# A change to a kernel

A Trainium2 kernel in raw Bass. Each change is traced through the code before it is run; then its result is given, and at the end why.

## The inputs

From the reference program:

~~~python
kernel_name = 'mk_gnn_ffn_d2_gnn_r32_1cc710'
~~~

The reference program's inputs, by name, type and shape:

~~~text
x: float32 [3125, 256]
src: int32 [50000]
dst: int32 [50000]
edge_weight: float32 [50000]
L0_gnn_weight: float32 [256, 256]
L0_gnn_bias: float32 [256]
L0_ffn_W_gat: float32 [256, 16]
L0_ffn_att_src: float32 [4, 4]
L0_ffn_att_dst: float32 [4, 4]
L0_ffn_b_gat: float32 [16]
L0_ffn_ln_gamma: float32 [16]
L0_ffn_ln_beta: float32 [16]
L0_ffn_W1: float32 [4, 256, 512]
L0_ffn_b1: float32 [4, 512]
L0_ffn_W2: float32 [4, 512, 256]
L0_ffn_b2: float32 [4, 256]
L0_ffn_edge_index: int32 [2, 32768]
L1_gnn_W1: float32 [256, 256]
L1_gnn_as1: float32 [4, 64]
L1_gnn_ad1: float32 [4, 64]
L1_gnn_b1: float32 [256]
L1_gnn_W2: float32 [256, 256]
L1_gnn_as2: float32 [4, 64]
L1_gnn_ad2: float32 [4, 64]
L1_gnn_b2: float32 [256]
L1_gnn_WN: float32 [256, 256]
L1_gnn_asN: float32 [4, 64]
L1_gnn_adN: float32 [4, 64]
L1_gnn_bN: float32 [256]
L1_ffn_Wr: float32 [256, 8]
L1_ffn_br: float32 [8]
L1_ffn_W1: float32 [8, 256, 512]
L1_ffn_b1: float32 [8, 512]
L1_ffn_W2: float32 [8, 512, 256]
L1_ffn_b2: float32 [8, 256]
L1_ffn_gamma: float32 [256]
L1_ffn_beta: float32 [256]
~~~

## The kernel

This version passes the check below. Parts that the changes do not touch are left out, as marked.

~~~python
from contextlib import ExitStack
import concourse.bass as bass
from concourse import mybir
P = 128
N = 3125
D = 256
E = 50000
EG = 32768
NT = (N + P - 1) // P
LAST = N - (NT - 1) * P
F = 512
WORK = 17476
PERM = 5
ALONE = 5
COPIES = 4
GN = 5
HEADS = 4
QD = 4
GROUP = 32
DB = 32
STEP = 2.0 ** 50
NS = 4 * NT
# ... lines 23 to 30 left out
AX = mybir.AxisListType
# ... lines 32 to 34 left out
I32 = mybir.dt.int32
# ... lines 36 to 41 left out
class Chain:
    def __init__(self, eng, sem):
        self.eng, self.sem, self.n, self.base, self.i, self.per = eng, sem, 0, 0, None, 0
    def enter(self, i, per):
        self.i, self.per, self.base, self.n = i, per, self.base + self.n, 0
    def leave(self, trips):
        assert self.n == self.per, (self.n, self.per)
        self.i, self.base, self.n = None, self.base + self.per * trips, 0
    def next(self, ins):
        ins.then_inc(self.sem, 1)
        self.n += 1
        at = self.base + self.n
        self.eng.wait_ge(self.sem, at if self.i is None else self.i * self.per + at)
def setup(nc, block, m, x_in):
    made, zeroed, iotas = m.sem("const_made"), m.sem("x_zeroed"), m.sem("iota_made")
    steps, prefixed = m.sem("setup_steps"), m.sem("setup_prefixed")
# ... lines 58 to 102 left out
    for k, at, n in blocks:
        ins = nc.tensor.transpose(m.psum[1][0:n, k * P:(k + 1) * P], hi[:, at:at + n], m.ident[:, :])
    ins.then_inc(turned, 1)
    for g in range(groups):
        hots = m.rank_hot[g % 2]
# ... lines 108 to 126 left out
    width = len(blocks) * P
    keys = m.rank_keys[:, 0:width]
    ps_before, ps_total, ps_own = m.psum[0][:, 0:NT], m.psum[0][:, 64:64 + NT], m.psum[0][:, 128:128 + NT]
    total, add, total_i = small
    def mark(g, b):
        ins = nc.vector.tensor_scalar(m.rank_hot[g % 2][:, b, 0:width], keys, float(g * NT + b), None, ALU.is_equal)
# ... lines 133 to 136 left out
    for k, at, n in blocks:
        ins = nc.vector.tensor_copy(keys[0:n, k * P:(k + 1) * P], m.psum[1][0:n, k * P:(k + 1) * P])
    chain.next(ins)
    for slot in slots:
        ins = nc.vector.memset(slot, 0.0)
# ... lines 142 to 144 left out
        at = slice(g * NT, (g + 1) * NT)
# ... lines 146 to 174 left out
    loaded, cleared, rec_filled = (m.sem(f"{name}_{s}") for s in ("loaded", "cleared", "recfilled"))
    steps, spans, spanned, passed, brought = (m.sem(f"{name}_{s}") for s in ("steps", "spans", "spanned", "passed", "brought"))
    keyed, turned, hot, owned, ends, sums, counted, taken = (
        m.sem(f"{name}_{s}") for s in ("keyed", "turned", "hot", "owned", "ends", "sums", "counted", "taken"))
    key, hi, val = m.sort_key[:, 0:fc], m.sort_hi[:, 0:fc], m.sort_val[:, 0:fc]
    w, lo_i, place = m.sort_w[:, 0:fc], m.sort_lo[:, 0:fc], m.sort_place[:, 0:fc]
    small = m.sort_small
    own, total, nchunk, cend, add = (small[:, k, 0:NT] for k in range(5))
    total_i = m.sort_small_i[:, :]
    slots = m.sort_hi2[:, 0:fc], m.sort_row_f[:, 0:fc]
    span, ps_span = m.fine_span, m.psum[1][:, 0:P]
    past, ps_bucket = m.work[0:NT, 0:ncol], m.psum[2][:, 0:ncol]
# ... lines 187 to 217 left out
        chain = Chain(dve, steps)
# ... lines 219 to 247 left out
    def __init__(self, m, name, key, val, key_in, val_in):
        self.loaded, self.cleared = m.sem(f"{name}_loaded"), m.sem(f"{name}_cleared")
        self.edges = key_in.shape[0]
        self.fc = columns_for(self.edges)
        self.key, self.val = key[:, 0:self.fc], val[:, 0:self.fc]
        self.parts = (self.key, key_in), (self.val, val_in)
# ... lines 254 to 267 left out
    steps, spans, spanned, hots, summed = (m.sem(f"{name}_{s}") for s in ("steps", "spans", "spanned", "hots", "summed"))
    keyed, turned_in, hot, owned, ends, sums, counted, taken = (
        m.sem(f"{name}_{s}") for s in ("keyed", "turnedin", "hot", "owned", "ends", "sums", "counted", "taken"))
    key, hi, val = keys.key, m.sort_hi[:, 0:fc], keys.val
    lo_i, place, slot = m.sort_lo[:, 0:fc], m.sort_place[:, 0:fc], m.sort_w[:, 0:fc]
    row, valid = m.sort_row[:, 0:fc], m.sort_hi2[:, 0:fc]
    small = m.fine_small
    own, nchunk, cend = small[:, 0, :], small[:, 1, :], small[:, 2, :]
    total, add = (small[:, 3 + k, 0:NT] for k in range(2))
    total_i = m.fine_small_i[:, 0:NT]
    slots = slot, m.sort_row_f[:, 0:fc]
# ... lines 279 to 293 left out
        chain = Chain(dve, steps)
# ... lines 295 to 304 left out
        to_row, to_col, high, low = (record[:, k, :] for k in range(4))
# ... lines 306 to 323 left out
        last = cend[:, NS - 1:NS]
# ... lines 325 to 333 left out
    return sum(1 for g in range(f + 1) if scaled_by_act(g))
def turn_edges(nc, block, m, name, record, rec):
    built, scaled, moved, steps = (m.sem(f"{name}_{s}") for s in ("built", "scaled", "moved", "steps"))
    ps = [m.psum[k][:, 0:NCS] for k in range(3)]
    ring = m.turned_ring
    RS = len(ring)
# ... lines 340 to 365 left out
        chain = Chain(dve, steps)
# ... lines 367 to 379 left out
    to_row, to_col, high, low = (record[:, k, :] for k in range(4))
    ps = [m.psum[6][:, 0:ncol], m.psum[7][:, 0:ncol]]
    col_hot = [m.perm_col[s][:, 0:ncol] for s in range(PERM)]
    row_hot = m.perm_row
# ... lines 384 to 430 left out
def merge_edges(nc, block, m, name, edges, rec_dram, rec, index, ranked, unpack):
    ncol = NCS
    steps, back = m.sem(f"{name}_steps"), m.sem(f"{name}_back")
    parts = m.work[:, 0:COPIES * 3 * ncol].rearrange("p (k c) -> p k c", k=COPIES)
    @block.sync
    def _(sp):
        sp.wait_ge(ranked, 1)
        for k in range(COPIES):
            sp.wait_ge(m.scatter_sent[k], 16 * ((columns_for(edges) - TURNED) // COPIES))
            sp.dma_start(parts[:, k, :], rec_dram[k][0:P * ncol, :].rearrange("(p c) k -> p (c k)", p=P)).then_inc(back, 16)
    @block.vector
    def _(dve):
        chain = Chain(dve, steps)
        unpack(dve)
        dve.wait_ge(back, 16 * COPIES)
        nc.vector.tensor_tensor(parts[:, 0, :], parts[:, 0, :], parts[:, 1, :], ALU.add)
        chain.next(nc.vector.tensor_tensor(parts[:, 2, :], parts[:, 2, :], parts[:, 3, :], ALU.add))
        chain.next(nc.vector.tensor_tensor(rec, rec, parts[:, 0, :], ALU.add))
        chain.next(nc.vector.tensor_tensor(rec, rec, parts[:, 2, :], ALU.add))
        low = rec.rearrange("p (c k) -> p c k", k=3)[:, :, 0]
# ... lines 451 to 457 stand in the diff
        self.m, self.src, self.dst = m, src, dst
    def sums(self, nc, chain, g):
        at = slice(g * GN, (g + 1) * GN)
        chain.next(nc.vector.tensor_reduce(self.mean[:, at], self.src[:, at, :], AX.X, ALU.add))
        nc.vector.tensor_scalar(self.mean[:, at], self.mean[:, at], -1.0 / D, None, ALU.mult).then_inc(self.summed, 1)
    def squares(self, nc, act, g):
# ... lines 464 to 470 stand in the diff
        nc.scalar.activation(self.std[:, at], self.var[:, at], ACT.Sqrt, scale=1.0 / D, bias=self.m.eps[:, 0:1]).then_inc(self.squared, 1)
    def scale(self, nc, dve, chain, g):
        at = slice(g * GN, (g + 1) * GN)
        dve.wait_ge(self.squared, g + 1)
        chain.next(nc.vector.reciprocal(self.std[:, at], self.std[:, at]))
        for t in range(g * GN, (g + 1) * GN):
            ins = nc.vector.tensor_scalar(self.dst[:, t, :], self.src[:, t, :], self.mean[:, t:t + 1], self.std[:, t:t + 1], ALU.add, ALU.mult)
        ins.then_inc(self.done, 1)
def norm_rows(nc, block, m, norm, loaded=None):
# ... lines 480 to 482 left out
        chain = Chain(dve, norm.steps)
# ... lines 484 to 495 left out
class Weights:
    def __init__(self, m, name, w_in, src_in, dst_in, bias_in):
        self.m, self.ins = m, (w_in, src_in, dst_in, bias_in)
        self.loaded, self.steps = m.sem(f"{name}_loaded"), m.sem(f"{name}_steps")
    def load(self, sp):
        m = self.m
        w_in, src_in, dst_in, bias_in = self.ins
        sp.dma_start(m.next_w[:, :, 0:D], w_in.rearrange("(k p) n -> p k n", p=P)).then_inc(self.loaded, 16)
# ... lines 504 to 506 left out
    def fold(self, nc, dve):
        m = self.m
        chain = Chain(dve, self.steps)
        dve.wait_ge(self.loaded, 64)
        for k in range(2):
# ... lines 512 to 518 stand in the diff
    w1 = dh + 1 if att else dh
    hw = HEADS * w1
    rw = hw + HEADS if att else width
    loaded, turned, copied, made, taken, stored, steps = (
        m.sem(f"{name}_{s}") for s in ("loaded", "turned", "copied", "made", "taken", "stored", "steps"))
    if att:
        folded, atted, at_taken = (m.sem(f"{name}_{s}") for s in ("folded", "atted", "attaken"))
    POOLED, COPIED = 7, 6
    if prior is not None:
        scaled, moved, placed, kept, after = (m.sem(f"{name}_{s}") for s in ("scaled", "moved", "placed", "kept", "settled"))
    if norm is not None:
        after = norm.done
    sums = m.acc[:, :, :].rearrange("p t d -> p (t d)")[:, 0:NS * (dh + 1)].rearrange("p (s w) -> p s w", s=NS)
    def places(g):
# ... lines 533 to 542 left out
    rows = m.acc
# ... lines 544 to 569 left out
    def _(act):
        def keep_ends(g):
            last = min(4 * g + 4, NT)
            act.wait_ge(atted, last)
            n = (last - 4 * g) * P
            nc.scalar.copy(m.at_rows[0:2 * HEADS, g * 4 * P:g * 4 * P + n], ps_a[g % 2][:, 0:n]).then_inc(at_taken, 1)
        def copies(g, half):
            act.wait_ge(scaled, g + 1)
            at = POOLED + half * (COPIED // 2)
            for out, part in places(g)[at:at + COPIED // 2]:
                ins = nc.scalar.copy(out, part)
# ... lines 581 to 592 stand in the diff
                act.wait_ge(made, t - XS + 1)
            if prior == 1:
                nc.scalar.activation(turned_tile(t), ps_t[t % TB], ACT.Relu).then_inc(copied, 1)
            else:
# ... lines 597 to 602 stand in the diff
            for g in range(NT // 4 - 1, (NT + 3) // 4):
                keep_ends(g)
    @block.tensor
    def _(pe):
        def turn(t):
            if t >= TB:
                pe.wait_ge(copied, t - TB + 1)
            if after is not None:
                pe.wait_ge(after, t // GN + 1)
# ... lines 612 to 649 left out
    def _(dve):
        chain = Chain(dve, steps)
        def divide(g):
            of = slice(4 * GN * g, 4 * GN * (g + 1))
# ... lines 654 to 662 left out
        def join(g):
            tiles = slice(GN * g, GN * (g + 1))
# ... lines 665 to 678 left out
        def take(t):
# ... lines 680 to 689 left out
            nc.vector.tensor_copy(rows[:, t, rows_ends], ps_h[t % TB][:, width:n_w]).then_inc(taken, 1)
        def ones_for(tiles):
            nc.vector.memset(rows[:, tiles, 0:hw].rearrange("p t (h w) -> p t h w", h=HEADS)[:, :, :, dh], 1.0)
        if prior is None:
            if att:
                ones_for(slice(0, NT))
                if not early:
# ... lines 697 to 707 stand in the diff
            divide(0)
            keep(0)
            divide(1)
# ... lines 711 to 722 left out
def sum_edges(nc, block, m, name, table, rec, index, bucket, bias_in, graphs):
    hot, summed, taken, biased, built, scaled, moved, steps, loaded, unpacked = (
        m.sem(f"{name}_{s}") for s in ("hot", "summed", "taken", "biased", "built", "scaled", "moved", "steps", "loaded", "unpacked"))
    own = columns_for(EG)
    fc = LATER + own
    row_hot = m.perm_row
    def of(g):
# ... lines 730 to 733 left out
    def due(c):
        n, per = fc, ready - behind - 1 - between
        return max(0, min(n, max(min(c * n // per, LATER), (c - between) * n // per)))
    f = m.sums
    RS, PS = len(f.rows), len(f.hot)
    landed = [m.dma_sem(f"{name}_landed{s}") for s in range(RS)]
# ... lines 740 to 762 left out
        chain = Chain(dve, steps)
# ... lines 764 to 828 left out
def attend_edges(nc, block, m, name, width, table, at_dram, nch, lows, rows_in, bucket, own_hot, starts, trip_count, weights=None, expert=None):
    dh = width // HEADS
    w1 = dh + 1
    hw = HEADS * w1
    rw = hw + HEADS
    U = GROUP // (2 * QD)
    PD = 2 * QD
    s_ = lambda n: m.sem(f"{name}_{n}")
    passed, staged, fenced, masked, turned, reduced, lifted, leaked, top, exped, shrunk, turned2, evacd, summed, taken, steps, acc_in, at_in, tabled, ready = (
        s_(n) for n in ("passed", "staged", "fenced", "masked", "turned", "reduced", "lifted", "leaked", "top", "exped", "shrunk", "turned2", "evacd", "summed", "taken", "steps",
                        "accin", "atin", "tabled", "ready"))
    landed = [m.dma_sem(f"{name}_landed{s}") for s in range(U)]
    f = m.flash
    rows = f.narrow_rows if width < D else [f.rows[s][:, :, 0:rw] for s in range(U)]
    acc = m.acc[:, :, :].rearrange("p t d -> p (t d)")[:, 0:NS * w1].rearrange("p (s w) -> p s w", s=NS)
    flat = m.psum_all[:, :, :].rearrange("p b n -> p (b n)")
# ... lines 845 to 850 left out
    reset = f.reset[:, 0:2 * nch]
    running = f.running
    dst, fifth_dst = f.dst[:, 0:nch], f.fifth_dst[:, 0:nch]
# ... lines 854 to 867 left out
        def gather(w, k, first=False):
# ... lines 869 to 911 left out
        def body(w, k, turn, last=None):
# ... lines 913 to 999 left out
        def body(w, k, last=None):
# ... lines 1001 to 1045 left out
        def body(w, k, last=None):
# ... lines 1047 to 1052 left out
        at = f.at[0:NS, :, :].rearrange("p q d -> p (q d)")
# ... lines 1054 to 1067 left out
    acc = m.acc[:, :, :].rearrange("p t d -> p (t d)")[:, 0:NS * (dh + 1)].rearrange("p (s w) -> p s w", s=NS)
# ... lines 1069 to 1072 left out
    pairs = [(acc[DB * h:DB * (h + 1), :, :].rearrange("p (t j) w -> p t j w", j=4)[:, :, j, 0:dh], h, j) for h in range(HEADS) for j in range(4)]
# ... lines 1074 to 1077 left out
    steps, scaled, moved, copied, placed, joined, based, turned, out, summed = (
        m.sem(f"{name}_{s}") for s in ("steps", "scaled", "moved", "copied", "placed", "joined", "based", "turned", "out", "summed"))
# ... lines 1080 to 1084 left out
    sums = m.acc[:, :, :].rearrange("p t d -> p (t d)")[:, 0:NS * (dh + 1)].rearrange("p (s w) -> p s w", s=NS)
# ... lines 1086 to 1356 left out
def experts(nc, block, m, name, ne, out, turned, norm, end):
# ... lines 1358 to 1402 left out
    def _(act):
        def gelu(e, i, s):
            for f in range(KF):
                act.wait_ge(hidden, i * KF + (e * trips * KF + f + 1))
                act.wait_ge(made, i * GN + (e * NT + 1))
                nc.scalar.activation(ht[s][:, f, :].rearrange("p (a n) -> p a n", a=2), ps_h[f % 2], ACT.Gelu,
                                     bias=m.b1[e % 2][:, f:f + 1]).then_inc(gelud, 1)
# ... lines 1410 to 1425 left out
    def _(dve):
        def add(e, i):
            for j in range(GN):
                t = i * GN + j
                gate = m.gates[:, e, bass.ds(t, 1)]
# ... lines 1431 to 1438 left out
        for e in range(ne):
            dve.wait_ge(m.expert_got[e], 32)
            if e == ne - 1:
                chain = Chain(dve, norm.steps)
                for i in range(trips):
# ... lines 1444 to 1446 left out
                    if i:
                        norm.scale(nc, dve, chain, i - 1)
                        end.group(nc, dve, i - 1)
                norm.scale(nc, dve, chain, trips - 1)
                end.group(nc, dve, trips - 1)
# ... lines 1452 to 1480 stand in the diff
    @block.vector
    def _(dve):
# ... lines 1483 to 1491 stand in the diff
        for e in range(1, NE):
            to = slots[:, NE - 1 - e, :]
            sp.dma_start(to[:, 0:2 * F].rearrange("p (k f) -> p k f", k=2), w1_in[e].rearrange("(k p) f -> p k f", p=P)).then_inc(loaded, 16)
            with nc.allow_non_contiguous_dma(reason="512 biases to the partitions of their features"):
                sp.dma_start(to[:, 2 * F + KF * D:2 * F + KF * D + KF], b1_in[e].rearrange("(k p) -> p k", p=P)).then_inc(loaded, 16)
            sp.dma_start(to[:, 2 * F:2 * F + KF * D].rearrange("p (k d) -> p k d", k=KF), w2_in[e].rearrange("(k p) d -> p k d", p=P)).then_inc(loaded, 16)
            sp.dma_start(to[:, 2 * F + KF * D + KF:], b2_in[e].partition_broadcast(P)).then_inc(loaded, 16)
# ... lines 1499 to 1530 stand in the diff
        def turn(c):
            pe.wait_ge(landed[c % RS], 16 * (c // RS + 1))
            if c >= 2:
# ... lines 1534 to 1537 left out
        def hide(c):
# ... lines 1539 to 1546 left out
            ins.then_inc(hidden, 1)
        def show(c, e):
            if c >= 2:
                pe.wait_ge(evacd, c - 1)
            for k in range(KF):
                pe.wait_ge(gelud, KF * c + k + 1)
                ins = nc.tensor.matmul(ps_y[c % 2], f.ht[c % 2][:, k, :], slots[:, e, 2 * F + k * D:2 * F + (k + 1) * D], start=k == 0, stop=k == KF - 1)
            ins.then_inc(made, 1)
# ... lines 1555 to 1566 stand in the diff
        pe.wait_ge(numbered, 1)
        pe.wait_ge(m.expert_early, 64)
        pe.wait_ge(loaded, 64 * (NE - 1))
# ... lines 1570 to 1579 left out
    def _(act):
# ... lines 1581 to 1587 left out
        act.wait_ge(numbered, 1)
        act.wait_ge(m.expert_early, 64)
        act.wait_ge(loaded, 64 * (NE - 1))
        for c in range(TILES):
# ... lines 1592 to 1595 left out
            if c >= 2:
                act.wait_ge(made, c - 1)
            act.wait_ge(hidden, c + 1)
# ... lines 1599 to 1606 stand in the diff
        by = lambda a: a.rearrange("p (k e t) -> p k e t", k=K, e=NE)
        sel, flat = by(f.sel), [P, K * NE, NT]
        lists = [sel[:, k, :, :].rearrange("p e t -> p t e") for k in range(K)]
        pairs = f.pairs.rearrange("p (t i j) -> p t i j", t=NT, i=NE)
        earlier = f.earlier.rearrange("p (t e) -> p t e", t=NT)
# ... lines 1612 to 1614 left out
        chain.next(nc.vector.scalar_tensor_tensor(lists[0], earlier, 1.0, mask, ALU.is_lt, ALU.mult))
        nc.vector.tensor_tensor(lists[1], mask, lists[0], ALU.subtract).then_inc(chosen, 1)
        dve.wait_ge(counted, 1)
        chain.next(nc.vector.tensor_copy(f.total, ps_total))
# ... lines 1619 to 1633 stand in the diff
        nc.vector.tensor_scalar(f.row_i, f.place_i, P - 1, None, ALU.bitwise_and)
# ... lines 1635 to 1681 stand in the diff
                e.update(zip(range(c, c + BATCH), numbers(mybir.EngineType.DVE, c)))
# ... lines 1683 to 1690 stand in the diff
            evacuate(c, e.pop(c))
# ... lines 1692 to 1707 stand in the diff
        self.m, self.norm = m, norm
    def begin(self, nc, dve):
        m = self.m
        dve.wait_ge(self.loaded, 32)
        nc.vector.tensor_tensor(m.x[:, :, :], m.x[:, :, :], m.prod[:, 0, :].unsqueeze(1).to_broadcast([P, NT, D]), ALU.add).then_inc(self.based, 1)
        dve.wait_ge(self.based, 1)
    def group(self, nc, dve, g):
# ... lines 1715 to 1717 left out
        nc.vector.tensor_tensor(m.xn[:, at, :], m.xn[:, at, :], m.bias[:, :].unsqueeze(1).to_broadcast([P, GN, D]), ALU.mult).then_inc(self.scaled, 1)
# ... lines 1719 to 1726 left out
    def store(self, block, y_out):
        m = self.m
        @block.sync
        def _(sp):
            n_stored = 0
            for g in range(NT // GN):
                sp.wait_ge(self.made, g + 1)
                first, last = g * GN, min((g + 1) * GN, NT - 1)
# ... lines 1735 to 1741 left out
def memory(nc, ctx):
    m = Memory()
    def sb(name, shape, dt=F32):
        return ctx.enter_context(nc.sbuf_tensor(name, shape, dt))
# ... lines 1746 to 1760 left out
    flat = m.xt[:, :, :].rearrange("p k n -> p (k n)")
# ... lines 1762 to 1814 left out
    m.small, m.idle = sb("small", [P, 16]), sb("idle", [P, 3])
    m.gates = sb("gates", [P, 4, NT])
    m.expert_rows = sb("expert_rows", [P, 14], I32)
# ... lines 1818 to 1824 stand in the diff
        for d in shape:
            n *= d
        v = m.work[:, at[0]:at[0] + n]
        at[0] += n
        if len(shape) == 2:
            v = v.rearrange("p (a b) -> p a b", a=shape[0])
        if len(shape) == 3:
            v = v.rearrange("p (a b c) -> p a b c", a=shape[0], b=shape[1])
        return v
# ... lines 1834 to 1840 left out
    slots = GROUP // (2 * QD)
# ... lines 1842 to 1859 left out
    m.w1, m.w2, m.b1, m.b2 = zip((view(2, F), view(4, D), view(4), view(D)), other)
    assert at[0] <= WORK
# ... lines 1862 to 1869 stand in the diff
    def small(n, dt=F32):
        v = flat[:, at_flat[0]:at_flat[0] + n]
# ... lines 1872 to 1894 stand in the diff
        if m.semaphores is None:
            m.semaphores = max(nc.free_semaphores) + 1 - 2 * SEMAPHORES
    def __enter__(self):
        nc, m = self.nc, self.m
        self.ctx = ExitStack()
        mine, other = m.semaphores + m.turn * SEMAPHORES, m.semaphores + (1 - m.turn) * SEMAPHORES
        numbers = iter(range(mine, mine + SEMAPHORES))
        m.sem = lambda name: self.ctx.enter_context(nc.semaphore(name, num=next(numbers)))
        self.block = nc.Block()
        block = self.block.__enter__()
        @block.sync
        def _(sp):
            sp.sem_clear(range(other, other + SEMAPHORES))
        m.turn = 1 - m.turn
        return block
    def __exit__(self, *error):
        self.block.__exit__(*error)
        return self.ctx.__exit__(*error)
def program(nc, a, y_out):
# ... lines 1914 to 1920 stand in the diff
        ends_gate = nc.dram_tensor("ends_gate", [2 * HEADS, NT * P], F32).ap()
        ends_att = nc.dram_tensor("ends_att", [2 * HEADS, NT * P], F32).ap()
        sorted_dram = [nc.dram_tensor(f"sorted{c}", [P * NCS + P, 3], F32).ap() for c in range(COPIES)]
        xn, hidden = m.xn[:, :, :], m.hidden
        m.scatter_sent = [m.dma_sem(f"scatter_sent{k}") for k in range(COPIES)]
        m.expert_early = m.dma_sem("expert_early")
# ... lines 1927 to 1931 left out
        def place(block, k):
# ... lines 1933 to 1959 left out
        with Stage(nc, m) as block:
            norm = Norm(m, "norm1", m.x[:, :, :], xn)
            project(nc, block, m, "gate", a["L0_ffn_W_gat"], 16, m.xn, table_gate, a["L0_ffn_att_src"], a["L0_ffn_att_dst"], ends_gate, norm=norm,
                    keep_rows=table_rows)
        layers = (("W1", "as1", "ad1", "b1"), ("W2", "as2", "ad2", "b2"), ("WN", "asN", "adN", "bN"))
        first_experts = a["L0_ffn_W1"], a["L0_ffn_b1"], a["L0_ffn_W2"], a["L0_ffn_b2"]
        def weights(k):
            return Weights(m, f"l{k}w", *(a["L1_gnn_" + s] for s in layers[k]))
        with Stage(nc, m) as block:
# ... lines 1969 to 1979 stand in the diff
        with Stage(nc, m) as block:
            norm = Norm(m, "norm4", xn, xn)
# ... lines 1982 to 2007 left out
~~~

## The check

Each version is built for the chip and then run in the instruction-level simulator with its race detector on. The run must end, and the outputs must be finite and agree with the reference within bounds. A version can fail by a data race, a semaphore race, a deadlock, NaN or inf, wrong values, a read of memory that it has not written, or a refusal by the build. The simulator fills memory that was never written with NaN and refuses most reads of bytes that still belong to an earlier tile. The race detector takes semaphore waits and drains, with what follows from them, as order. Queue order serves between TensorE's matmuls and transposes, except in the row-tile case below; on another engine it does not order a compute instruction's write after an earlier compute instruction's read, whatever the distance. It also counts as data races, when nothing orders them, two engines on one PSUM bank and 32-partition quadrant, reads included; two matmuls from different row tiles of one tiling mode into one bank and quadrant; and two Pool instructions in which different Q7 cores both read or both write the same 16 partitions, the cores being counted from each operand's start partition. A wait on an engine's compute instruction covers its earlier compute instructions. Most reads of SBUF or PSUM bytes last written under another tensor's name are refused, padding included.

## Change 1, to the kernel above

~~~diff
--- before.py
+++ after.py
@@ -451,7 +451,8 @@
         nc.vector.tensor_copy(index, rec.rearrange("p (c k) -> p c k", k=3)[:, :, 1])
         chain.next(nc.vector.tensor_scalar(low, low, -1.0, None, ALU.add))
 class Norm:
-    def __init__(self, m, name, src, dst):
+    def __init__(self, m, name, src, dst, scratch=None):
+        self.scratch = m.squares if scratch is None else scratch
         self.summed, self.squared, self.filled, self.steps, self.done = (
             m.sem(f"{name}_{s}") for s in ("summed", "squared", "filled", "steps", "done"))
         self.mean, self.var, self.std = (m.stats[:, k, 0:NT] for k in range(3))
@@ -464,7 +465,7 @@
         at = slice(g * GN, (g + 1) * GN)
         act.wait_ge(self.summed, g + 1)
         for t in range(g * GN, (g + 1) * GN):
-            ins = nc.scalar.activation(self.m.squares[:, t % GN, :], self.src[:, t, :], ACT.Square, bias=self.mean[:, t:t + 1],
+            ins = nc.scalar.activation(self.scratch[:, t % GN, :], self.src[:, t, :], ACT.Square, bias=self.mean[:, t:t + 1],
                                        accum_out=self.var[:, t:t + 1])
         ins.then_inc(self.filled, 1)
         act.wait_ge(self.filled, g + 1)
@@ -512,7 +513,7 @@
             chain.next(nc.vector.tensor_tensor(m.prod[:, :, :], m.next_w[:, :, 0:D], m.att[:, k, :].unsqueeze(1).to_broadcast([P, 2, D]), ALU.mult))
             chain.next(nc.vector.tensor_reduce(m.next_w[:, :, D + k * HEADS:D + (k + 1) * HEADS], m.prod[:, :, :].rearrange("p k (h c) -> p k h c", h=HEADS),
                                                AX.X, ALU.add))
-def project(nc, block, m, name, w_in, width, src, table, att_src=None, att_dst=None, at_dram=None, keep_t=None, after=None, prior=None, norm=None, others=(), keep_rows=None):
+def project(nc, block, m, name, w_in, width, src, table, att_src=None, att_dst=None, at_dram=None, keep_t=None, after=None, prior=None, norm=None, others=(), keep_rows=None, arrive=None):
     early = w_in is None
     att = early or att_src is not None
     dh = width // HEADS
@@ -581,12 +582,13 @@
             ins.then_inc(placed, 1)
         if norm is not None:
             norm.squares(nc, act, 0)
-            norm.squares(nc, act, 1)
+            if arrive is None:
+                norm.squares(nc, act, 1)
         if prior is not None:
             for half in range(4):
                 copies(half // 2, half % 2)
         for t in range(NT):
-            if norm is not None and t % GN == 0 and 0 < t // GN < NT // GN - 1:
+            if arrive is None and norm is not None and t % GN == 0 and 0 < t // GN < NT // GN - 1:
                 norm.squares(nc, act, t // GN + 1)
             act.wait_ge(turned, t + 1)
             if t >= XS and keep_t is None:
@@ -597,6 +599,8 @@
                 nc.scalar.copy(turned_tile(t), ps_t[t % TB]).then_inc(copied, 1)
             if prior is not None and t % GN in (2, 3) and t // GN + 2 < NT // GN:
                 copies(t // GN + 2, t % GN - 2)
+            if arrive is not None and t % GN == 1 and t // GN + 1 < NT // GN:
+                norm.squares(nc, act, t // GN + 1)
             if att and t % 4 == 3 and t >= 7:
                 keep_ends(t // 4 - 1)
         if att:
@@ -697,11 +701,19 @@
                     fold()
             if norm is not None:
                 norm_chain = Chain(dve, norm.steps)
-                for g in range(NT // GN):
+                for g in range(NT // GN if arrive is None else 1):
+                    if arrive is not None:
+                        arrive(dve, g)
                     norm.sums(nc, norm_chain, g)
                 norm.scale(nc, dve, norm_chain, 0)
             for t in range(NT):
-                if norm is not None and t % GN == 0 and t // GN + 1 < NT // GN:
+                more = norm is not None and t // GN + 1 < NT // GN
+                if more and arrive is None and t % GN == 0:
+                    norm.scale(nc, dve, norm_chain, t // GN + 1)
+                if more and arrive is not None and t % GN == 0:
+                    arrive(dve, t // GN + 1)
+                    norm.sums(nc, norm_chain, t // GN + 1)
+                if more and arrive is not None and t % GN == 3:
                     norm.scale(nc, dve, norm_chain, t // GN + 1)
                 take(t)
         else:
@@ -1452,29 +1464,43 @@
                 continue
             with dve.Fori(0, trips) as i:
                 add(e, i)
-def chosen_experts(nc, block, m, name, out, params, rows_dram, y_dram, gate_params, norm, weights):
+def chosen_experts(nc, block, m, name, out, params, rows_dram, y_dram, gate_params, weights):
     NE, K, SIDE = 4, 2, NT + 2
-    TILES, KF, BATCH = K * SIDE, F // P, 6
+    PARTS = ((0, 0, NT), (1, 0, CUT), (1, CUT, NT))
+    sizes = [last - first + 2 for _, first, last in PARTS]
+    starts = [sum(sizes[:p]) for p in range(len(PARTS))]
+    TILES, KF, BATCH = sum(sizes), F // P, 7
+    assert TILES % BATCH == 0
+    def part_of(c):
+        return max(p for p in range(len(PARTS)) if c >= starts[p])
+    def part_of_entry(n):
+        return 0 if n < NT else 1 if n < NT + CUT else 2
     loaded, chosen, counted, steps, hotted, matched, listed, numbered = (
         m.sem(f"{name}_{s}") for s in ("loaded", "chosen", "counted", "steps", "hotted", "matched", "listed", "numbered"))
     equal, turned, copied, staged, hidden, gelud, made, evacd, combined = (
         m.sem(f"{name}_{s}") for s in ("equal", "turned", "copied", "staged", "hidden", "gelud", "made", "evacd", "combined"))
     f = m.chosen
     RS, YS, BS = len(f.rows), len(f.y), len(f.back)
-    landed = [m.sem(f"{name}_landed{s}") for s in range(RS)]
-    stored = [m.sem(f"{name}_stored{s}") for s in range(YS)]
-    fetched = [m.sem(f"{name}_fetched{s}") for s in range(BS)]
+    landed = [m.dma_sem(f"{name}_landed{s}") for s in range(RS)]
+    stored = [m.dma_sem(f"{name}_stored{s}") for s in range(YS)]
+    fetched = [m.dma_sem(f"{name}_fetched{s}") for s in range(BS)]
     w1_in, b1_in, w2_in, b2_in = params
     slots = f.weights
     ps_before, ps_total = m.psum[1][:, 0:K * NE * NT], m.psum[2][:, 0:K * NE * NT]
-    ps_list = m.psum[1][:, 256:256 + TILES]
+    ps_list = m.psum[1][:, 256:256 + 2 * SIDE * len(PARTS)].rearrange("p (k c) -> p k c", k=len(PARTS))
     ps_t = [m.psum[b][:, 0:2 * P].rearrange("p (k n) -> p k n", k=2) for b in (0, 7)]
     ps_h = [m.psum[3 + b] for b in range(2)]
     ps_y = [m.psum[5 + b][:, 0:D] for b in range(2)]
-    FROM = SIDE + 7
+    FROM = starts[1] + 7
+    until = starts[2] + 5
     def returns(c):
-        n, per = NT, TILES - FROM
-        return range((c - FROM) * n // per, (c + 1 - FROM) * n // per) if c >= FROM else range(0)
+        if c < FROM:
+            return range(0)
+        if c <= until:
+            per = until - FROM
+            return range((c - FROM) * NT // per, (c + 1 - FROM) * NT // per) if c < until else range(0)
+        per = TILES - until - 1
+        return range(NT + (c - until - 1) * CUT // per, NT + (c - until) * CUT // per)
     def numbers(engine, c):
         return nc.values_load_multi_w_load_instructions(f.number_i[0:1, c:c + BATCH], [engine], min_val=0, max_val=NE - 1,
                                                         skip_runtime_bounds_check_because="3 minus a count of at most three true comparisons")[1]
@@ -1483,9 +1509,9 @@
         chain = Chain(dve, steps)
         chain.next(nc.vector.memset(f.reset, 1.0))
         chain.next(nc.vector.memset(f.reset.rearrange("p (e t) -> p e t", t=NT)[:, :, 0], 0.0))
+        chain.next(nc.vector.memset(f.reset.rearrange("p (k e t) -> p k e t", k=K, e=NE)[:, 1, :, CUT], 0.0))
         chain.next(nc.vector.memset(f.reset8, 1.0))
-        chain.next(nc.vector.memset(f.reset8.rearrange("p (k e) -> p k e", k=K)[:, :, 0], 0.0))
-        chain.next(nc.vector.tensor_scalar(f.token, m.iota[:, 0:NT], float(P), m.pid[:, 0:1], ALU.mult, ALU.add))
+        chain.next(nc.vector.memset(f.reset8.rearrange("p (k e) -> p k e", e=NE)[:, :, 0], 0.0))
     on_scalar, mask = gate_nodes(nc, block, m, "gates", *gate_params)
     @block.sync
     def _(sp):
@@ -1499,32 +1525,34 @@
         weights.load(sp)
         for c in range(TILES):
             sp.wait_ge(evacd, c + 1)
-            sp.dma_start(y_dram[c // SIDE][c % SIDE * P:(c % SIDE + 1) * P, :], f.y[c % YS]).then_inc(stored[c % YS], 16)
+            p = part_of(c)
+            sp.dma_start(y_dram[p][(c - starts[p]) * P:(c - starts[p] + 1) * P, :], f.y[c % YS]).then_inc(stored[c % YS], 16)
     @block.gpsimd
     def _(pool):
         def fetch(c):
-            if c % SIDE == 0:
-                pool.wait_ge(listed, c // SIDE + 1)
+            if c in starts:
+                pool.wait_ge(listed, starts.index(c) + 1)
             if c >= RS:
                 pool.wait_ge(turned, c - RS + 1)
             nc.gpsimd.indirect_dma_start(
                 out=f.rows[c % RS], out_offset=None, in_=rows_dram,
                 in_offset=bass.IndirectOffsetOnAxis(ap=f.list_i[:, c:c + 1], axis=0)).then_inc(landed[c % RS], 16)
         def bring_back(n):
-            if n % NT == 0:
+            p = part_of_entry(n)
+            if n in (0, NT, NT + CUT):
                 for s in range(YS):
-                    pool.wait_ge(stored[s], 16 * len(range(s, SIDE * (n // NT + 1), YS)))
+                    pool.wait_ge(stored[s], 16 * len(range(s, starts[p] + sizes[p], YS)))
             if n >= BS:
                 pool.wait_ge(combined, n - BS + 1)
             nc.gpsimd.indirect_dma_start(
-                out=f.back[n % BS], out_offset=None, in_=y_dram[n // NT],
+                out=f.back[n % BS], out_offset=None, in_=y_dram[p],
                 in_offset=bass.IndirectOffsetOnAxis(ap=f.place_i[:, n:n + 1], axis=0)).then_inc(fetched[n % BS], 16)
         pool.wait_ge(m.rows_kept, 16 * (NT // GN))
         for c in range(TILES):
             fetch(c)
             for n in returns(c):
                 bring_back(n)
-        for n in range(NT, K * NT):
+        for n in range(NT + CUT, K * NT):
             bring_back(n)
     @block.tensor
     def _(pe):
@@ -1555,12 +1583,14 @@
         pe.wait_ge(chosen, 1)
         nc.tensor.matmul(ps_before, m.before[:, :], f.sel, start=True, stop=True)
         nc.tensor.matmul(ps_total, m.ones[:, :], f.sel, start=True, stop=True).then_inc(counted, 1)
-        for k in range(K):
-            for t in range(NT):
-                if t % GN == 0:
-                    pe.wait_ge(hotted, (k * NT + t) // GN + 1)
-                ins = nc.tensor.matmul(ps_list[:, k * SIDE:(k + 1) * SIDE], f.row_hot[:, k * NT + t, :], f.col_hot[:, k * NT + t, :],
-                                       start=t == 0, stop=t == NT - 1)
+        n_hot = 0
+        for p, (k, first, last) in enumerate(PARTS):
+            for t in range(first, last):
+                if (t - first) % GN == 0:
+                    n_hot += 1
+                    pe.wait_ge(hotted, n_hot)
+                ins = nc.tensor.matmul(ps_list[:, p, :], f.row_hot[:, k * NT + t, :], f.col_hot[:, k * NT + t, :],
+                                       start=t == first, stop=t == last - 1)
             ins.then_inc(matched, 1)
         turn(0)
         turn(1)
@@ -1599,8 +1629,12 @@
             for j in range(KF):
                 nc.scalar.activation(f.ht[c % 2][:, j, :], ps_h[c % 2][:, j * P:(j + 1) * P], ACT.Gelu,
                                      bias=slots[:, e[c % BATCH], 2 * F + KF * D + j:2 * F + KF * D + j + 1]).then_inc(gelud, 1)
-        for g in range(NT // GN):
-            norm.squares(nc, act, g)
+    def combine(dve, n):
+        t = n % NT
+        dve.wait_ge(fetched[n % BS], 16 * (n // BS + 1))
+        if n >= NT:
+            dve.wait_ge(combined, n - NT + 1)
+        nc.vector.scalar_tensor_tensor(out[:, t, :], f.back[n % BS], f.gate[:, n:n + 1], out[:, t, :], ALU.mult, ALU.add).then_inc(combined, 1)
     @block.vector
     def _(dve):
         chain = Chain(dve, m.sem(f"{name}_more"))
@@ -1619,15 +1653,19 @@
         nc.vector.tensor_tensor(f.place, ps_before, f.total, ALU.subtract)
         chain.next(nc.vector.tensor_tensor_scan(f.upto, f.reset, f.total, 0.0, ALU.mult, ALU.add))
         nc.vector.tensor_tensor(f.place, f.place, f.upto, ALU.add)
-        chain.next(nc.vector.tensor_scalar(f.count, f.upto.rearrange("p (e t) -> p e t", t=NT)[:, :, NT - 1], float(P - 1), None, ALU.add))
+        for p, (k, first, last) in enumerate(PARTS):
+            ins = nc.vector.tensor_scalar(f.count[:, p * NE:(p + 1) * NE], by(f.upto)[:, k, :, last - 1], float(P - 1), None, ALU.add)
+        chain.next(ins)
         chain.next(nc.vector.tensor_copy(f.count_i, f.count))
         chain.next(nc.vector.tensor_scalar(f.count_i, f.count_i, 7, None, ALU.logical_shift_right))
         chain.next(nc.vector.tensor_copy(f.tiles, f.count_i))
         chain.next(nc.vector.tensor_tensor_scan(f.ends, f.reset8, f.tiles, 0.0, ALU.mult, ALU.add))
         chain.next(nc.vector.tensor_tensor(f.base, f.ends, f.tiles, ALU.subtract))
         chain.next(nc.vector.tensor_scalar(f.base, f.base, float(P), None, ALU.mult))
-        by_expert = f.place.rearrange("p (e t) -> p e t", t=NT)
-        chain.next(nc.vector.tensor_tensor(by_expert, by_expert, f.base.unsqueeze(2).to_broadcast(flat), ALU.add))
+        for p, (k, first, last) in enumerate(PARTS):
+            places = by(f.place)[:, k, :, first:last]
+            ins = nc.vector.tensor_tensor(places, places, f.base[:, p * NE:(p + 1) * NE].unsqueeze(2).to_broadcast([P, NE, last - first]), ALU.add)
+        chain.next(ins)
         chain.next(nc.vector.tensor_tensor(f.place, f.place, f.sel, ALU.mult))
         chain.next(nc.vector.tensor_reduce(f.pos.rearrange("p (k t) -> p k t", k=K), by(f.place).rearrange("p k e t -> p k t e"), AX.X, ALU.add))
         chain.next(nc.vector.tensor_copy(f.place_i, f.pos))
@@ -1635,47 +1673,37 @@
         chain.next(nc.vector.tensor_scalar(f.col_i, f.place_i, 7, None, ALU.logical_shift_right))
         nc.vector.tensor_copy(f.row, f.row_i)
         chain.next(nc.vector.tensor_copy(f.col, f.col_i))
-        def hots(k):
-            for g in range(NT // GN):
-                at = slice(k * NT + g * GN, k * NT + (g + 1) * GN)
-                n = k * (NT // GN) + g + 1
-                nc.vector.tensor_tensor(f.col_hot[:, at, :], m.iota[:, 0:SIDE].unsqueeze(1).to_broadcast([P, GN, SIDE]),
-                                        f.col[:, at].unsqueeze(2).to_broadcast([P, GN, SIDE]), ALU.is_equal).then_inc(equal, 1)
-                nc.vector.tensor_tensor(f.row_hot[:, at, :], m.iota[:, :].unsqueeze(1).to_broadcast([P, GN, P]),
-                                        f.row[:, at].unsqueeze(2).to_broadcast([P, GN, P]), ALU.is_equal)
+        n_hot = [0]
+        def hots(p):
+            k, first, last = PARTS[p]
+            for t in range(first, last, GN):
+                many = min(GN, last - t)
+                at, tiles = slice(k * NT + t, k * NT + t + many), slice(t, t + many)
+                n_hot[0] += 1
+                n = n_hot[0]
+                nc.vector.tensor_tensor(f.col_raw[:, at, :], m.iota[:, 0:SIDE].unsqueeze(1).to_broadcast([P, many, SIDE]),
+                                        f.col[:, at].unsqueeze(2).to_broadcast([P, many, SIDE]), ALU.is_equal).then_inc(equal, 1)
+                nc.vector.tensor_tensor(f.row_hot[:, at, :], m.iota[:, :].unsqueeze(1).to_broadcast([P, many, P]),
+                                        f.row[:, at].unsqueeze(2).to_broadcast([P, many, P]), ALU.is_equal)
                 dve.wait_ge(equal, n)
-                nc.vector.tensor_tensor(f.col_hot[:, at, :], f.col_hot[:, at, :],
-                                        f.token[:, g * GN:(g + 1) * GN].unsqueeze(2).to_broadcast([P, GN, SIDE]), ALU.mult).then_inc(hotted, 1)
-        def take_list(k):
-            dve.wait_ge(matched, k + 1)
-            nc.vector.tensor_copy(f.list_i[:, k * SIDE:(k + 1) * SIDE], ps_list[:, k * SIDE:(k + 1) * SIDE]).then_inc(listed, 1)
+                nc.vector.tensor_tensor(f.col_hot[:, at, 0:SIDE], f.col_raw[:, at, :], m.iota[:, tiles].unsqueeze(2).to_broadcast([P, many, SIDE]), ALU.mult)
+                nc.vector.tensor_scalar(f.col_hot[:, at, SIDE:2 * SIDE], f.col_raw[:, at, :], m.pid[:, 0:1], None, ALU.mult).then_inc(hotted, 1)
+        def take_list(p):
+            n = sizes[p]
+            dve.wait_ge(matched, len(PARTS) if p else 1)
+            chain.next(nc.vector.tensor_copy(f.low[:, starts[p]:starts[p] + n], ps_list[:, p, SIDE:SIDE + n]))
+            nc.vector.scalar_tensor_tensor(f.list_i[:, starts[p]:starts[p] + n], ps_list[:, p, 0:n], float(P), f.low[:, starts[p]:starts[p] + n], ALU.mult, ALU.add).then_inc(listed, 1)
         hots(0)
-        past = f.past.rearrange("p (k c e) -> p k c e", k=K, c=SIDE)
-        bounds = f.ends.rearrange("p (k e) -> p k e", k=K)[:, :, 0:NE - 1]
-        chain.next(nc.vector.tensor_tensor(past, m.iota[:, 0:SIDE].unsqueeze(1).unsqueeze(3).to_broadcast([P, K, SIDE, NE - 1]),
-                                           bounds.unsqueeze(2).to_broadcast([P, K, SIDE, NE - 1]), ALU.is_ge))
-        chain.next(nc.vector.tensor_reduce(f.number.rearrange("p (k c) -> p k c", k=K), past, AX.X, ALU.add))
+        past = f.past.rearrange("p (c e) -> p c e", e=NE - 1)
+        for p in range(len(PARTS)):
+            of = [P, sizes[p], NE - 1]
+            ins = nc.vector.tensor_tensor(past[:, starts[p]:starts[p] + sizes[p], :], m.iota[:, 0:sizes[p]].unsqueeze(2).to_broadcast(of),
+                                          f.ends[:, p * NE:(p + 1) * NE - 1].unsqueeze(1).to_broadcast(of), ALU.is_ge)
+        chain.next(ins)
+        chain.next(nc.vector.tensor_reduce(f.number, past, AX.X, ALU.add))
         take_list(0)
         chain.next(nc.vector.tensor_scalar(f.number, f.number, -1.0, float(NE - 1), ALU.mult, ALU.add))
         nc.vector.tensor_copy(f.number_i, f.number).then_inc(numbered, 1)
-        hots(1)
-        chain.next(nc.vector.tensor_tensor(by(f.place), sel, m.gates[:, :, :].unsqueeze(1).to_broadcast([P, K, NE, NT]), ALU.mult))
-        chain.next(nc.vector.tensor_reduce(f.gate.rearrange("p (k t) -> p k t", k=K), by(f.place).rearrange("p k e t -> p k t e"), AX.X, ALU.add))
-        take_list(1)
-        def evacuate(c, e):
-            dve.wait_ge(made, c + 1)
-            if c >= YS:
-                dve.wait_ge(stored[c % YS], 16 * (c // YS))
-            nc.vector.tensor_tensor(f.y[c % YS], ps_y[c % 2], slots[:, e, 2 * F + KF * D + KF:], ALU.add).then_inc(evacd, 1)
-        def combine(n):
-            t = n % NT
-            dve.wait_ge(fetched[n % BS], 16 * (n // BS + 1))
-            if n >= NT:
-                dve.wait_ge(combined, n - NT + 1)
-            nc.vector.scalar_tensor_tensor(out[:, t, :], f.back[n % BS], f.gate[:, n:n + 1], out[:, t, :], ALU.mult, ALU.add).then_inc(combined, 1)
-        dve.wait_ge(numbered, 1)
-        dve.wait_ge(m.expert_early, 64)
-        dve.wait_ge(loaded, 64 * (NE - 1))
         e = {}
         def stage(c):
             if c % BATCH == 0:
@@ -1683,8 +1711,22 @@
             if c >= 2:
                 dve.wait_ge(hidden, c - 1)
             nc.vector.tensor_copy(f.w1[c % 2].rearrange("p k f -> p (k f)"), slots[:, e[c], 0:2 * F]).then_inc(staged, 1)
+        dve.wait_ge(numbered, 1)
+        dve.wait_ge(m.expert_early, 64)
+        dve.wait_ge(loaded, 64 * (NE - 1))
         stage(0)
         stage(1)
+        hots(1)
+        hots(2)
+        chain.next(nc.vector.tensor_tensor(by(f.place), sel, m.gates[:, :, :].unsqueeze(1).to_broadcast([P, K, NE, NT]), ALU.mult))
+        chain.next(nc.vector.tensor_reduce(f.gate.rearrange("p (k t) -> p k t", k=K), by(f.place).rearrange("p k e t -> p k t e"), AX.X, ALU.add))
+        take_list(1)
+        take_list(2)
+        def evacuate(c, e):
+            dve.wait_ge(made, c + 1)
+            if c >= YS:
+                dve.wait_ge(stored[c % YS], 16 * (c // YS))
+            nc.vector.tensor_tensor(f.y[c % YS], ps_y[c % 2], slots[:, e, 2 * F + KF * D + KF:], ALU.add).then_inc(evacd, 1)
         for c in range(TILES):
             if c + 2 < TILES:
                 stage(c + 2)
@@ -1692,16 +1734,12 @@
             if c == FROM - 4:
                 weights.fold(nc, dve)
             for n in returns(c):
-                combine(n)
-        norm_chain = Chain(dve, norm.steps)
-        for g in range(NT // GN):
-            for n in range(NT + g * GN, NT + (g + 1) * GN):
-                combine(n)
-            dve.wait_ge(combined, NT + (g + 1) * GN)
-            norm.sums(nc, norm_chain, g)
-            if g:
-                norm.scale(nc, dve, norm_chain, g - 1)
-        norm.scale(nc, dve, norm_chain, NT // GN - 1)
+                combine(dve, n)
+    def arrive(dve, g):
+        for n in range(max(NT + CUT, NT + g * GN), NT + (g + 1) * GN):
+            combine(dve, n)
+        dve.wait_ge(combined, NT + (g + 1) * GN)
+    return arrive
 class Finish:
     def __init__(self, m, norm):
         self.loaded, self.based, self.scaled, self.made, self.stored = (m.sem(f"fin_{s}") for s in ("loaded", "based", "scaled", "made", "stored"))
@@ -1818,7 +1856,7 @@
     m.finish_rows = [m.work[:, b:b + GN * D].rearrange("p (t d) -> p t d", t=GN) for b in (0, GN * D, 2 * GN * D)]
     m.slot_xt = [m.work[:, 256 * j:256 * (j + 1)].rearrange("p (k n) -> p k n", k=2) for j in range(4)]
     m.w_mat = m.work[:, 1100:1100 + 2 * (D + 2 * HEADS)].rearrange("p (k n) -> p k n", k=2)
-    m.at_rows = m.work[:, 2000:2000 + NT * P]
+    m.at_rows = m.work[:, 2400:2400 + NT * P]
     at = [0]
     def view(*shape):
         n = 1
@@ -1862,8 +1900,9 @@
     f = m.chosen = Memory()
     at[0] = 15000 - 3 * 2308
     f.weights = view(4, 2308)
-    at[0] = 2000
-    f.rows, f.y, f.w1 = [view(D) for _ in range(4)], [view(D) for _ in range(4)], [view(2, F) for _ in range(2)]
+    f.squares = m.work[:, 1100:1100 + GN * D].rearrange("p (k d) -> p k d", k=GN)
+    at[0] = 2400
+    f.rows, f.y, f.w1 = [view(D) for _ in range(4)], [view(D) for _ in range(3)], [view(2, F) for _ in range(2)]
     f.xt, f.ht = [view(2, P) for _ in range(3)], [view(4, P) for _ in range(2)]
     assert at[0] <= 15000 - 3 * 2308
     at_flat = [0]
@@ -1872,23 +1911,26 @@
         at_flat[0] += n
         return v if dt == F32 else v.bitcast(dt)
     f.sel, f.place, f.upto, f.total, f.reset = (small(8 * NT) for _ in range(5))
-    f.pairs, f.earlier, f.token = small(16 * NT), small(4 * NT), small(NT)
-    f.count, f.tiles, f.ends, f.base, f.reset8 = (small(8) for _ in range(5))
-    f.count_i = small(8, I32)
+    f.pairs, f.earlier = small(16 * NT), small(4 * NT)
+    f.count, f.tiles, f.ends, f.base, f.reset8 = (small(12) for _ in range(5))
+    f.count_i = small(12, I32)
     f.pos, f.row, f.col, f.gate = (small(2 * NT) for _ in range(4))
     f.place_i, f.row_i, f.col_i = (small(2 * NT, I32) for _ in range(3))
-    f.past, f.number = small(6 * (NT + 2)), small(2 * (NT + 2))
-    f.number_i, f.list_i = (small(2 * (NT + 2), I32) for _ in range(2))
+    f.past, f.number = small(3 * (2 * NT + 6)), small(2 * NT + 6)
+    f.number_i, f.list_i = (small(2 * NT + 6, I32) for _ in range(2))
     f.back = [small(D) for _ in range(8)]
-    f.col_hot = small(2 * NT * (NT + 2)).rearrange("p (c n) -> p c n", c=2 * NT)
+    f.low = small(2 * NT + 6)
+    f.col_raw = small(NT * (NT + 2)).bitcast(BF16).rearrange("p (c n) -> p c n", c=2 * NT)
     assert at_flat[0] <= 2 * NT * P
-    f.row_hot = m.acc[:, :, :].rearrange("p t d -> p (t d)")[:, 0:2 * NT * P].rearrange("p (c n) -> p c n", c=2 * NT)
+    f.row_hot = m.acc[:, :, :].rearrange("p t d -> p (t d)")[:, 0:NT * P].bitcast(BF16).rearrange("p (c n) -> p c n", c=2 * NT)
+    f.col_hot = m.acc[:, :, :].rearrange("p t d -> p (t d)")[:, NT * P:NT * P + 2 * NT * (NT + 2)].bitcast(BF16).rearrange("p (c n) -> p c n", c=2 * NT)
     m.next_w = m.rec[:, 0:2 * (D + 2 * HEADS)].rearrange("p (k n) -> p k n", k=2)
     m.next_bias = m.rec[:, 600:600 + D]
     m.psum_all = ctx.enter_context(nc.psum_tensor("psum", [P, 8, 512], F32))
     m.psum = [m.psum_all[:, k, :] for k in range(8)]
     return m
 SEMAPHORES = 52
+CUT = 18
 class Stage:
     def __init__(self, nc, m):
         self.nc, self.m = nc, m
@@ -1914,7 +1956,7 @@
     with ExitStack() as ctx:
         m = memory(nc, ctx)
         table_rows = nc.dram_tensor("table_rows", [NT * P, D], F32).ap()
-        table_y = [nc.dram_tensor(f"table_y{k}", [(NT + 2) * P, D], F32).ap() for k in range(2)]
+        table_y = [nc.dram_tensor(f"table_y{k}", [(n + 2) * P, D], F32).ap() for k, n in enumerate((NT, CUT, NT - CUT))]
         table_sum = nc.dram_tensor("table_sum", [NT * P, D], F32).ap()
         table_gate = nc.dram_tensor("table_gate", [NT * P, 24], F32).ap()
         table_att = nc.dram_tensor("table_att", [NT * P, D + 2 * HEADS], F32).ap()
@@ -1969,11 +2011,14 @@
             attend_edges(nc, block, m, "gatt", 16, table_gate, ends_gate, NCFG, m.lows[0], m.sources[0], m.bucket[1], m.own_hot[0][0:NS, :],
                          m.starts[0][:, :], m.trips[0:1, 1:2], expert=first_experts)
         with Stage(nc, m) as block:
-            chosen_experts(nc, block, m, "ffn0", m.x, first_experts, table_rows, table_y,
-                           (a["L0_ffn_b_gat"], a["L0_ffn_ln_gamma"], a["L0_ffn_ln_beta"]), Norm(m, "norm2", m.x[:, :, :], xn), weights(0))
+            arrive = chosen_experts(nc, block, m, "ffn0", m.x, first_experts, table_rows, table_y,
+                                    (a["L0_ffn_b_gat"], a["L0_ffn_ln_gamma"], a["L0_ffn_ln_beta"]), weights(0))
+            project(nc, block, m, "l0p", None, D, m.xn, table_att, at_dram=ends_att,
+                    norm=Norm(m, "norm2", m.x[:, :, :], xn, m.chosen.squares), arrive=arrive)
         for k in range(len(layers)):
-            with Stage(nc, m) as block:
-                project(nc, block, m, f"l{k}p", None, D, m.xn if k == 0 else hidden, table_att, at_dram=ends_att, prior=k - 1 if k else None)
+            if k:
+                with Stage(nc, m) as block:
+                    project(nc, block, m, f"l{k}p", None, D, hidden, table_att, at_dram=ends_att, prior=k - 1)
             with Stage(nc, m) as block:
                 attend_edges(nc, block, m, f"l{k}e", D, table_att, ends_att, NCF, m.lows[1], m.sources[1], m.bucket[2], m.own_hot[1][0:NS, :],
                              m.starts[1][:, :], m.trips[0:1, 2:3], weights=weights(k + 1) if k + 1 < len(layers) else None)
~~~

### Trace

1. The diff, hunk by hunk.
- Norm gains `scratch`, and `squares` writes there.
- `project` gains `arrive`. ACT then does `squares(g+1)` at t%5==1, and DVE does sums at t%5==0 and scale at t%5==3.
- `chosen_experts` splits its two lists into three `PARTS`, with new `sizes`, `starts`, `BATCH`, `ps_list`, `FROM`, `until` and `returns`. `landed`, `stored` and `fetched` become `dma_sem`.
- `reset` and `reset8` get zeros per part. SP stores and Pool `fetch`/`bring_back` index by part.
- The PE list matmuls go by part. ACT loses its squares. DVE counts, bases and hots go by part, with bf16 `col_raw`, `col_hot` and `row_hot`. `take_list` merges two halves.
- DVE order: `stage(0)` and `stage(1)` move before `hots(1)`, and the tail combines move into `arrive`.
- Memory: `at_rows` moves to 2400, `f.y` has 3 slots, `f.squares` is at 1100, and the hots go to `m.acc`. There are three `table_y` tensors. The l0p stage merges into ffn0's.

2. Sizes. NT=25 and CUT=18, so sizes are 27, 20, 9, starts are 0, 27, 47, and TILES=56. 56 % 7 = 0, so the assert holds. `number_i`, `list_i` and `low` have 2*25+6=56 columns. Does a part fit? `lists[0]` holds the earlier of a node's two experts, so at most three experts occur in a list. Tiles are at most floor((128n+381)/128) = n+2, giving 27, 20 and 9, which match.

3. Prefixes. `reset` is zero at t=0 of each (k,e), and for k=1 also at t=18, so `upto` restarts for part 2. `count` takes column `last - 1` of each part, and `reset8` is zero at columns 0, 4, 8. The unchained loops end in `chain.next(ins)`, whose wait covers the earlier instructions. The values agree.

4. Lists. `col_hot` holds tile numbers up to 24 and partition numbers up to 127, exact in bf16. Both operands are bf16. `ps_list` takes columns 256 to 418 of bank 1. Part 1's matmuls wait for `hotted` 6, signalled after `take_list(0)`'s read on DVE. `take_list(1)` waits for `matched` 3, so no PE write is left in bank 1. PE's hot counts are 5, 4 and 2, as on DVE.

5. Space. The small views sum to 1000+500+72+200+150+168+56+112+2048+56+675 = 5037 of 6400 floats. In `work`: rows to 3424, y to 4192, w1 to 6240, xt to 7008, ht to 8032, under 8076. `col_hot` ends at 4550 of `m.acc`, inside the 6400 used before.

6. Semaphores of the merged stage. Before: 17 + 16 + 1 + norm 5 + weights 2 = 41, plus `gate_nodes`, within 52, so `gate_nodes` uses at most 11. After: 17 + 1 + 2 + 10 for project + 5 = 35, plus at most 11, which is 46.

7. Does `at_rows` overwrite `f.y` while stores read it? `keep_ends(0)` and `keep_ends(1)` write 2400 to 3424, which are `f.rows`, already read by PE. `keep_ends(2)` writes 3424 to 3936 at t=15, after `turned` 16, which needs norm group 3. `arrive(dve, 3)` combines 43 and 44, and `bring_back(43)` waited on all stores. That chain orders the write.

8. Does `ones_for` overwrite the hots in `m.acc` early? DVE has passed `matched` 3, so PE is finished with them. Project's PSUM writes wait for `norm.done`, which follows all of DVE's evacuations and, through `squared`, ACT's gelus.

9. `returns` by hand. FROM=34, until=52. c=34..51 return 0..24, one or two each. c=52 returns none. For c above 52, per=56-52-1=3, so c=53 gives 25..30, c=54 gives 31..36, c=55 gives 37..42. The rate jumps to six per tile while `f.back` has 8 slots. Can Pool still feed PE at this rate?

10. Pool's order is `fetch(c)`, then every `bring_back` of `returns(c)`. After `fetch(53)` come 25..30; n=30 waits for `combined` 23, whose combine(22) is in DVE's c=50. That is behind by enough. After `fetch(54)` come 31..36; n=36 waits for `combined, n - BS + 1` = 29, hence combine(28). Only then is `fetch(55)` issued.

11. combine(28) belongs to returns(53) on DVE, behind `stage(55)` and `evacuate(53)`. `stage(55)` waits for `hidden` 54, so hide(53). `evacuate(53)` waits for `made` 54, so show(53), which needs the gelus of tile 53. Hence `fetch(55)` needs hide(53) and show(53) finished.

12. Does PE need `fetch(55)` before show(53)? `turn(55)` waits on `landed[3]` for it. PE calls `turn(0)` and `turn(1)` ahead of its loop, whose body is left out. Three `f.xt` buffers, two `ps_h` banks and DVE's own `stage(c + 2)` before `evacuate(c)` all fit a loop in which iteration c first does turn(c+2), then hide(c), with show following. In that order turn(55) stands before hide(53) and show(53). The cycle is then closed: turn(55) on fetch(55), fetch(55) on bring_back(36), bring_back(36) on combine(28), combine(28) on evacuate(53), evacuate(53) on show(53), show(53) behind turn(55). If ACT copies tile c+2 before the gelus of c, the same cycle closes through ACT.

13. Did the earlier rate avoid it? There 25 entries were spread over 54-34=20 tiles, at most two per tile. Pool's wait seven entries back then fell several tiles behind, so the lookahead of two never mattered. Only the new six-per-tile tail does.

14. The project side: scale for group g+1 now stands at t%5==3. take(2) must not need turn(5); a PE lookahead of two passes and three would stall. Those lines are left out too.

15. Weighing. Arithmetic, space and the overlays hold. The fault expected first is the wait cycle at tiles 53 to 55 on Pool, DVE and PE. It does not depend on timing, only on PE turning two tiles ahead, which the two leading turns suggest. Forecast: the run stops with engines waiting on each other.

Verdict before the run: it deadlocks (chance of passing: 22 in 100).

### Result

The version deadlocked.

~~~text
DeadlockException: Deadlock detected!
simulate(): machine quiescent with 6 timeline(s) still parked — deadlock:
  Core 0: DVE waits for PE, PE waits for PL, PL waits for DVE.
  The program has branches, so an instruction said to be still to come may never run.
  Core 0: DVE is stuck at I-32498 (EventSemaphore, just before kernel.py:1729): ffn0_made (Sem220) is 53 and must be >= 54. PE I-29039 (Matmult, kernel.py:1581) would add 1, but comes 20 instructions after I-28991, where PE is stuck; 2 more instructions would add to it.
  Core 0: PE is stuck at I-28991 (EventSemaphore, just before kernel.py:1564): ffn0_landed3 (Sem134) is 208 and must be >= 224. PL I-26082 (DMACopy, kernel.py:1537) would add 16, but comes 9 instructions after I-26065, where PL is stuck.
  Core 0: PL is stuck at I-26065 (RegisterMove, just before kernel.py:1547): ffn0_combined (Sem222) is 25 and must be >= 26. DVE I-32508 (TensorScalarPtr, kernel.py:1637) would add 1, but comes 4 instructions after I-32498, where DVE is stuck; 24 more instructions would add to it.
  Core 0: SP is stuck at I-25706 (DMACopy, kernel.py:1529): ffn0_evacd (Sem221) is 53 and must be >= 54. DVE I-32499 (TensorTensor, kernel.py:1729) would add 1, but comes 2 instructions after I-32498, where DVE is stuck; 2 more instructions would add to it.
  Core 0: ACT is stuck at I-31058 (TensorCopy, kernel.py:1613): ffn0_turned (Sem215) is 55 and must be >= 56. PE I-28993 (Matmult, kernel.py:1564) would add 1, but comes 2 instructions after I-28991, where PE is stuck.
~~~

## Trying a fix

Steps 9 to 12 found it. PE lacks `landed[3]` 224 for tile 55, DVE lacks `made` 54 in `evacuate(53)`, and Pool lacks `combined` 26: it already sticks at `bring_back(33)`, before entry 36. Two successive `returns` may hold at most eight entries; `until` forces twelve.

~~~diff
--- before.py
+++ after.py
@@ -1493,5 +1493,5 @@
     ps_y = [m.psum[5 + b][:, 0:D] for b in range(2)]
     FROM = starts[1] + 7
-    until = starts[2] + 5
+    until = starts[2] + 2
     def returns(c):
         if c < FROM:
~~~

With `until` 49, tiles 50 to 55 return three entries each, six over two tiles, and tiles 34 to 48 return at most two each. Before `fetch(55)` Pool then needs only combine(31 + 8 - 8 - 0) or earlier work, all ahead of `evacuate(53)`. Entry 25 waits for stores up to tile 46, while Pool has fetched tile 50, so that wait ends. All 43 entries stay covered. The merged projection, never reached so far, is the remaining risk. Chance of passing: 73 in 100.

The patched version passed the check.

The run confirms that the ring is gone and that the merged projection completes in the simulator; the patched version was not run on a chip. The patch cures the fault and keeps the change. It gives up some spread: the first list's 25 returns now share 15 tiles instead of 18. By the same count twelve `f.back` slots would also open the ring, since entry 36 would then need combine(24), and they would fit: 5037 + 4 * 256 = 6061 floats of 6400. That was not run, and it takes four more semaphores from `m.dma_sem`, whose definition is left out. The limit of eight entries holds for two successive `returns` with a fetch behind them; no fetch stands behind `returns(55)`. In the forecast, "combine(31 + 8 - 8 - 0)" is just combine(31), in `returns(52)`.

## Why change 1 failed

Deciding rule, from the code and the message: an engine does not pass an unmet wait in its stream, so a slot wait must not stand before a fetch that the awaited combine itself needs.

The kernel before the change spread its first-list returns thinly and brought every second-list entry back after its loop, where no fetch stood behind it.

A chip would hang too: unsatisfiable semaphore waits are a cause of hangs that the Trainium skill's page on debugging hangs names.

The trace in hindsight. The forecast was right, with the right cause; steps 9 to 12 decided it. Step 12 is false in "turn(55) stands before hide(53) and show(53)": DVE is past `stage(55)`, which waits for `hidden` 54, so hide(53) had run; of the two, turn(55) stands before show(53) alone. The loop order there rested on left-out lines, and the message confirms the part that matters. Step 10 used n=36 and combine(28), a true but later wait. Step 13's "seven entries back" is off by one: entry n waits for combine(n - 8), as step 10 has it. Step 14's doubt about the lookahead also rested on left-out lines; the patched version keeps those project lines, so its run settles it for the simulator.

To carry over. When ring-buffer returns are interleaved with prefetches on one queue, compare the returns per step with the slots and the consumer's lag. Then check whether a slot wait can stand before a fetch that the consumer's own progress needs.
